# A change to a kernel

A Trainium2 kernel in raw Bass. Each change is traced through the code before it is run; then its result is given, and at the end why.

## The inputs

From the reference program:

~~~python
kernel_name = 'mk_gnn_ffn_d1_gnn_r8_b8a4d5'
~~~

The reference program's inputs, by name, type and shape:

~~~text
x: float32 [1250, 768]
src: int32 [41250]
dst: int32 [41250]
L0_gnn_W1: float32 [768, 768]
L0_gnn_att_src1: float32 [768]
L0_gnn_att_dst1: float32 [768]
L0_gnn_b1: float32 [768]
L0_gnn_W2: float32 [768, 768]
L0_gnn_att_src2: float32 [768]
L0_gnn_att_dst2: float32 [768]
L0_gnn_b2: float32 [768]
L0_ffn_Wqkv: float32 [768, 2304]
L0_ffn_Wproj: float32 [768, 768]
L0_ffn_Wrouter: float32 [768, 8]
L0_ffn_W1: float32 [8, 768, 384]
L0_ffn_W2: float32 [8, 384, 768]
L0_ffn_ln1_g: float32 [768]
L0_ffn_ln1_b: float32 [768]
L0_ffn_ln2_g: float32 [768]
L0_ffn_ln2_b: float32 [768]
~~~

## The kernel

This version passes the check below. Parts that the changes do not touch are left out, as marked.

~~~python
import math
import numpy as np
import concourse.bass as bass
from concourse import mybir
from contextlib import ExitStack
N = 1250
P = 125
T = N // P
D = 768
KD = D // 128
HALF = D // 2
EDGES = 41250
H = 12
HD = D // H
NE = 8
FF = 384
KF = FF // 128
EPS = 1e-5
SLOPE = 0.2
FAR = 1e30
CHUNKS = [(0, 418), (418, 416), (834, 416)]
GQ = 250
# ... lines 23 to 29 stand in the diff
ROW = D + NE
SKIP = 4096
CUTS = ((0, 112), (112, P))
EROWS = -(-EDGES // 128)
WR_SPLIT, GAP, BOTH, GATES, INDEX, ETILE, ADDS, LAST_TILES, W2_SLOT = range(1, 10)
COUNTS, TOKENS = range(1, 3)
WR_HI, GAP_EXP = range(1, 3)
EPS_SET, EDGES_F, VIOL, FLAG, VALUES = range(1, 6)
EDGES_T, VIOL_SUM = range(1, 3)
ERAW_CLEAR, CONSTS, ROWS, LIMITS, TABLES, HEADS_CLEAR = range(1, 7)
LEAD = 3
CHOICES = 4
ECOLS = LEAD + 3 * 128
ALL_STEPS = 1 + LEAD + EROWS + (-(1 + LEAD + EROWS)) % 8
WINDOW = 38
STARTS = tuple(round(EDGES / 128 / T * j) for j in range(T))
DIGITS = 4
PACK = -(-N // DIGITS)
MOST = 62
ROUNDER = 12582912.0
DST_AT, DST_WIDE, DSTS = (0, 14, 26, WINDOW), 14, 4
SRC_WIDE, SRCS = 4, 3
SRC_BATCHES = -(-WINDOW // SRC_WIDE)
STEPS = T * WINDOW
FIRST, PERIOD, PARTS = 0, 14, 13
TURN0, TURN, EARLY, SLOTS = FIRST + 142, 32, 12, 21
AHEAD = 20
COUNT_READY = 8
MOMENTS_DVE = tuple(range(0, T, 2))
MOMENTS_ACT = tuple(t for t in range(T) if t not in MOMENTS_DVE)
NCOLS = STARTS[T - 1] + WINDOW
ODD, LAST_ODD = min(a for a in STARTS if a % 2), max(a for a in STARTS if a % 2)
ODDS = LAST_ODD + WINDOW + 1 - ODD
FARS = 3
COUNTS_IN_ROW = DIGITS * PACK
SELF = P // DIGITS + 1
ROWS_FROM, EARLY_TILES = 5, 8
EARLY_ES = EARLY_TILES * P
SCORES = T + ROWS_FROM
SOURCES = KD + T - ROWS_FROM
def linear(t, r):
# ... lines 71 to 102 left out
class Order:
    def __init__(self, eng, sem):
        self.eng, self.sem, self.base, self.turn, self.n = eng, sem, 0, 0, 0
# ... lines 106 to 108 left out
    def wait(self):
        self.eng.wait_ge(self.sem, self.turn + (self.base + self.n))
    def loop(self, i, per):
        self.base, self.n, self.turn, self.per = self.base + self.n, 0, i * per, per
    def end(self, turns):
        assert self.n == self.per, (self.n, self.per)
        self.base, self.n, self.turn = self.base + turns * self.per, 0, 0
def build(nc, x, src, dst, gw1, gas1, gad1, gb1, gw2, gas2, gad2, gb2,
# ... lines 117 to 241 left out
    val = put("val", [P, H // 2, T, 128], f32, at=VAT)
    HEADS = put.end
    outt = put("outt", [128, H // 2, T * 128], f32, at=VAT)
# ... lines 245 to 342 left out
    with ctx:
        ps = ctx.enter_context(nc.psum_tensor("ps", [128, 8 * BANK], f32))
        sems = {}
        def sem(name):
            if name not in sems:
                sems[name] = ctx.enter_context(nc.semaphore(name))
            return sems[name]
# ... lines 350 to 455 left out
        def linear2_act(act, between):
            for t in range(T):
# ... lines 458 to 472 left out
                between(t)
# ... lines 474 to 537 left out
        def linear2_dve(dve, order):
            for t in range(T - 1):
# ... lines 540 to 547 left out
                elif t == T - 2:
# ... lines 549 to 682 left out
        def agg_pe(pe, n):
            def sums(t, u, steps=range(2 * T)):
                for i in steps:
# ... lines 686 to 753 left out
            dve.wait_ge(sem("agg_hi"), 2 * t + (2 * T * n + 2))
            dve.tensor_tensor(halves(ptlo[:, t % 2, 0:1000]), two(0, P, 500), halves(pthi[:, t % 2, 0:1000]).bitcast(f32), ALU.subtract)
            dve.tensor_tensor(ptlo[:, t % 2, 1000:N], bank(2, P, 250), pthi[:, t % 2, 1000:N].bitcast(f32), ALU.subtract)\
                .then_inc(sem("agg_lo"), 1)
        def ending(dve, order, n, t, finish):
            order.did(dve.reciprocal(zsum[:, t % 2, 5:6], wsum[:, t:t + 1]))
            dve.wait_ge(sem("agg_sum"), t + (T * n + 3))
            order.wait()
            finish(t, t % 2)
        def agg_dve(dve, order, n, before, finish, after):
            def maximum(t):
                far_max(dve, order, n, t)
                shift_sum(dve, order, n, t)
                shift(dve, order, n, t)
            def step(k):
                if k + 1 < T:
                    weigh(dve, n, k + 1)
                if 0 < k < T:
                    lower(dve, n, k)
                before(k)
                if 0 <= k - 2 < T:
                    ending(dve, order, n, k - 2, finish)
                if k + 2 < T:
                    leaky(dve, n, k + 2)
                after(k)
                if k + 3 < T:
                    maximum(k + 3)
            lower(dve, n, 0)
            maximum(1)
            leaky(dve, n, 1)
            rest2(dve, T - 1)
            score2(dve, T - 1, 1)
            slopes2(dve, order, ROWS_FROM, T)
            maximum(2)
            for k in range(T + 3):
                step(k)
            dve.wait_ge(sem("agg_w"), T * (n + 1))
        PV0 = UNITS + RING
        PAIR = 2 * UNITS
        ROUGH_AT = ((3, 5, 7, 9, 11, 13, 15, 17, 19, 21), (6, 8, 9.5, 11, 12.5, 14, 15.5, 17, 20, 21.5))
        FIRST_ROUGH_AT, FIRST_MAXIMA_AT = (2.5,) + ROUGH_AT[0][1:], 4
# ... lines 795 to 801 stand in the diff
        def first(p, e):
            return isinstance(p, int) and p == 0 and e == 0
        def maxima_bank(p, e, i):
            return (3, 7)[i] if first(p, e) else 0
        def rough_at(p, e):
            return FIRST_ROUGH_AT if first(p, e) else ROUGH_AT[e]
        def place(e, j):
            n = UNITS * e + j
            return n % 3, 2 if n < 2 else 3
        def by_pool(j):
            return j % 5 in (0, 2, 4)
        def wait_lo(eng, p, e, j):
            n = UNITS * e + j
            pool = by_pool(j)
            each = sum(by_pool(k) == pool for k in range(PAIR))
            count = sum(by_pool(k) == pool for k in range(n + 1)) - sum(by_pool(k) == pool for k in range(n + 1, 0))
            eng.wait_ge(sem("pr_lo_pool" if pool else "pr_lo"), each * p + (count + 3))
        def attention_pe(pe):
            pe.sem_inc(sem("pv"), PV0)
            def project(p, between=None, ahead=None):
                pe.wait_ge(sem("wq_lo"), p + 2)
                if not isinstance(p, int) or p > 0:
                    pe.wait_ge(sem("m_set"), 3 * p)
                for m in range(2):
                    for c, (at, n) in enumerate(CHUNKS):
                        if m:
                            pe.wait_ge(sem("raw_set"), 6 * p + c + 1)
                            if c == 2 and ahead:
                                ahead()
                        for k in range(KD):
                            last = three(pe, bank(c, 128, n), wqhi[:, m, k, :], wqlo[:, m, k, :],
                                         xthi[:, k, at:at + n], xtlo[:, k, at:at + n], k == 0, k == KD - 1)
                        last.then_inc(sem("qk_raw"), 1)
                        if m == c == 0 and between:
                            between()
            def rough(p, e, t):
                if t == 0:
                    pe.wait_ge(sem("q_lo"), 2 * p + e + 1)
                    pe.wait_ge(sem("k_hi"), 2 * p + e + 1)
                    pe.wait_ge(sem("kst_set"), 2 * p + e + 1)
                    pe.wait_ge(sem("raw_set"), 6 * p + 6)
                    if e == 1 and first(p, 0):
                        pe.wait_ge(sem("max"), T)
                    elif e == 1:
                        pe.wait_ge(sem("m_set"), 3 * p + 2)
                else:
                    pe.wait_ge(sem("max"), 20 * p + 10 * e + t)
                    if e == 0 and t == TURNED_M[1][0] and not first(p, e):
# ... lines 850 to 855 left out
                tiles, b = TURNED_M[1 - e][i], maxima_bank(p, e, i) * BANK
                pe.wait_ge(sem("max"), 20 * p + 10 * e + tiles)
                if i == 0:
                    last = pe.transpose(ps[0:tiles, b:b + P], mcol[:, e, 0:tiles], ident[0:P, 0:P])
                else:
                    for t in range(TURNED_M[1 - e][0], T):
                        at = b + (t - TURNED_M[1 - e][0]) * P
                        last = pe.transpose(ps[0:1, at:at + P], mcol[:, e, t:t + 1], ident[0:P, 0:P])
                last.then_inc(sem("m_raw"), 1)
            def scores(p, e, j):
                g, kp = j // 5, j % 5
                b, ago = place(e, j)
                if first(p, e) and j * GQ == 5 * TURNED_M[1][0] * P:
                    pe.wait_ge(sem("m_set"), 2)
                pe.wait_ge(sem("exp"), PAIR * p + (UNITS * e + j - ago + 1 + 3))
                for z in range(2):
                    kt = 2 * kp + z
                    o = ps[0:P, (3 + b) * BANK + z * GQ:(3 + b) * BANK + (z + 1) * GQ]
                    pe.matmul(o, kst[:, e, kt * P:(kt + 1) * P], qst[:, e, g * GQ:(g + 1) * GQ],
                              start=True, stop=False)
                    last = pe.matmul(o, k2[:, e, kt * P:(kt + 1) * P], q2[:, e, g * GQ:(g + 1) * GQ],
                                     start=False, stop=True)
                last.then_inc(sem("st"), 1)
            def weighted(p, e, j):
                g, kp = j // 5, j % 5
                r = (UNITS * e + j) % RING
                wait_lo(pe, p, e, j)
                if kp == 0:
                    pe.wait_ge(sem("o_row"), 2 * NG * p + (NG * e + g + 1))
                    if not (isinstance(p, int) and p == H // 2 - 1 and NG * e + g >= NG + 2):
                        pe.wait_ge(sem("o_part"), 2 * NG * p + (NG * e + g + 1))
                if j == 0:
                    pe.wait_ge(sem("v_set"), 2 * p + e + 1)
                if j == 5 and first(p, e):
                    pe.wait_ge(sem("m_set"), 2)
                b = (6 + (NG * e + g) % 2) * BANK
                for z in range(2):
                    kt = 2 * kp + z
                    hi, lo = prhi[:, r, z * GQ:(z + 1) * GQ], prlo[:, r, z * GQ:(z + 1) * GQ]
                    pe.matmul(ps[:, b:b + GQ], vhi[e][:, kt, :], hi, start=kt == 0, stop=False)
                    pe.matmul(ps[0:HD, b:b + GQ], vlo[e][:, kt, :], hi, start=False, stop=False)
                    last = pe.matmul(ps[:, b:b + GQ], vhi[e][:, kt, :], lo, start=False, stop=kt == T - 1)
                last.then_inc(sem("pv"), 1)
            def start(p, e, between=lambda j: None):
                pe.wait_ge(sem("m_set"), 1 if first(p, e) else 3 * p + (e + 2))
# ... lines 901 to 910 stand in the diff
                    if first(p, e) and at == FIRST_MAXIMA_AT:
# ... lines 912 to 935 stand in the diff
                v_half(pe, i // 2, i % 2)
            v_turn(pe, T - 1)
            v_half(pe, T // 2 - 1, 0)
            pe.wait_ge(sem("tile_lo"), 3 * T + 2)
            project(0)
            v_half(pe, T // 2 - 1, 1)
            for t in range(T):
                rough(0, 0, t)
                if t == T - 1:
                    pe.wait_ge(sem("tile_yfree"), 3 * T + 1)
                    start(0, 0)
                v_half(pe, (T + t) // 2, t % 2)
                if t == TURNED_M[1][0] - 1:
                    maxima(0, 0, 0)
            pair(0, False)
            with pe.Fori(0, H // 2 - 2) as i:
                pair(i + 1, False)
            pair(H // 2 - 1, True)
        def attention_act(act):
            def split_qk(p):
                act.wait_ge(sem("wq_in"), 32 * p + 32)
                if not isinstance(p, int) or p > 0:
                    act.wait_ge(sem("qk_raw"), 6 * p)
                act.activation(wqhi[:, :, :, :].rearrange("p m k c -> p (m k c)"),
                               wqst[:, :, :, :].rearrange("p m k c -> p (m k c)"), ACT.Copy).then_inc(sem("wq_hi"), 1)
            def set_raw(p, chunks=range(6)):
                if (not isinstance(p, int) or p > 0) and chunks[0] == 0:
                    act.wait_ge(sem("qk_split"), 2 * p)
                for j in chunks:
                    m, c = j // 3, j % 3
                    at, n = CHUNKS[c]
                    act.wait_ge(sem("qk_raw"), 6 * p + (j + 1))
                    act.activation(raw[:, m, at:at + n], bank(c, 128, n), ACT.Copy).then_inc(sem("raw_set"), 1)
            def set_k(p, e):
                r = 64 * e
                act.wait_ge(sem("raw_set"), 6 * p + 6)
                act.wait_ge(sem("q_hi"), 2 * p + e + 1)
                act.activation(kst[64 - r:128 - r, e, :], raw[r:r + 64, 1, :], ACT.Copy).then_inc(sem("kst_set"), 1)
            def set_q(p, e):
                r = 64 * e
                act.activation(q2[r:r + 64, e, :], qst[r:r + 64, e, :].bitcast(f32), ACT.Copy).then_inc(sem("q2_set"), 1)
            def set_m(p, e, i):
                r = 64 * (1 - e)
                act.wait_ge(sem("m_raw"), 3 * p + (2 * e + i + 1))
                if i == 0:
                    if e == 1 or not isinstance(p, int) or p > 0:
                        act.wait_ge(sem("m_in"), 32 * p + 16 * e)
                    tiles = TURNED_M[1 - e][0]
                    act.activation(mrow[0:tiles, :], bank(maxima_bank(p, e, i), tiles, P), ACT.Copy).then_inc(sem("m_set"), 1)
                else:
                    at = P * TURNED_M[1 - e][0]
                    act.activation(q2[r:r + 1, e, at:N], bank(maxima_bank(p, e, i), 1, N - at), ACT.Copy).then_inc(sem("m_set"), 1)
            def numerators(p, e, g):
                act.wait_ge(sem("pv"), PAIR * p + (UNITS * e + 5 * g + 5 + PV0))
                if e == g == 0:
                    act.wait_ge(sem("v_set"), 2 * p + 2)
                b = (6 + (NG * e + g) % 2) * BANK
                act.activation(outt[64 * e:64 * e + HD, ds(p, 1), g * GQ:(g + 1) * GQ].rearrange("c o q -> c (o q)"),
                               ps[0:HD, b:b + GQ], ACT.Copy).then_inc(sem("o_part"), 1)
            def exps(p, e, between):
                for j in range(UNITS):
                    n = UNITS * e + j
                    act.wait_ge(sem("st"), PAIR * p + (n + 1))
                    act.wait_ge(sem("pv"), PAIR * p + (n + 1 + PV0 - RING))
                    act.activation(prhi[:, n % RING, :], bank(3 + n % 3, P, 2 * GQ), ACT.Exp, scale=float(HD) ** -0.5)
                    wait_lo(act, p, e, j - place(e, j)[1])
                    act.activation(prob[:, n % 3, :], bank(3 + n % 3, P, 2 * GQ), ACT.Exp, scale=float(HD) ** -0.5)\
                        .then_inc(sem("exp"), 1)
                    if j in between:
                        between[j]()
            def pair(p, last):
                steps = {SET_Q_AT: lambda: set_q(p, 1), MAXIMA_AT[0][0]: lambda: set_m(p, 1, 0)}
                more = {}
                if first(p, 0):
                    steps[1] = lambda: v_out(act, T - 1)
                    steps[math.ceil(FIRST_MAXIMA_AT) + 1] = lambda: set_m(0, 0, 1)
                else:
# ... lines 1013 to 1019 stand in the diff
                    for k in range(KD):
                        (steps, more)[k // 3][5 * (k % 3) + 9] = lambda k=k: split_act(act, 3, wpst, wphi, (k,))
                for g, j in enumerate(NUM_AT[0]):
                    steps[j] = lambda g=g: numerators(p, 0, g)
                if not isinstance(p, int) or p > 0:
                    steps[4] = lambda: numerators(p - 1, 1, NG - 1)
                exps(p, 0, steps)
                if not last:
                    for g, j in enumerate(NUM_AT[1]):
                        more[j] = lambda g=g: numerators(p, 1, g)
                    set_raw(p + 1, (0,))
                    numerators(p, 0, NG - 1)
                    set_raw(p + 1, range(1, 5))
                else:
                    more[4] = lambda: numerators(p, 0, NG - 1)
                    for t in range(2):
                        more[O_HI_AT[t]] = lambda t=t: o_hi(act, t)
                exps(p, 1, more)
            act.sem_inc(sem("exp"), 3)
            act.sem_inc(sem("o_part"), 2)
            for t in range(T // 2 - 1):
                if t:
                    v_higher(act, 2 * t + 2)
                v_higher(act, 2 * t + 3)
                v_out(act, t)
                if t == 2:
                    split_qk(0)
            set_raw(0)
            set_k(0, 0)
            v_out(act, T // 2 - 1)
            set_q(0, 0)
            for t in range(T // 2, T - 1):
                if t == T - 2:
                    set_m(0, 0, 0)
                v_out(act, t)
            set_k(0, 1)
            pair(0, False)
            with act.Fori(0, H // 2 - 2) as i:
                pair(i + 1, False)
            pair(H // 2 - 1, True)
        def lower_part(eng, p, e, j, done):
            n = UNITS * e + j
# ... lines 1062 to 1071 left out
        def attention_dve(dve, order):
# ... lines 1073 to 1075 left out
            def split(p, e, step):
                r = 64 * e
                if step == 0:
                    dve.wait_ge(sem("raw_set"), 6 * p + 3)
                    if not isinstance(p, int) or p > 0:
                        dve.wait_ge(sem("st"), PAIR * p + (UNITS * e - UNITS))
                    dve.tensor_copy(qst[r:r + 64, e, :], raw[r:r + 64, 0, :]).then_inc(sem("q_hi"), 1)
                elif step == 1:
                    dve.wait_ge(sem("raw_set"), 6 * p + 6)
                    dve.tensor_copy(kst[r:r + 64, e, :], raw[r:r + 64, 1, :]).then_inc(sem("k_hi"), 1)
                elif step == 2:
# ... lines 1087 to 1096 left out
            def pv_done(p, e, g):
                dve.wait_ge(sem("pv"), PAIR * p + (UNITS * e + 5 * g + 5 + PV0))
# ... lines 1099 to 1117 left out
            def quotients(p, g, both):
# ... lines 1119 to 1123 left out
                if isinstance(p, int) and p == H // 2 - 1 and g >= len(LAST_AT):
                    last.then_inc(sem("late_rows"), 1)
            def head(p, e, other, steps, ending):
                for j in range(UNITS):
                    for at in (j - 0.5, j):
                        if other is not None and at in rough_at(p, e):
                            maximum(*other, rough_at(p, e).index(at))
                    if not by_pool(j):
                        lower_part(dve, p, e, j, "pr_lo")
                    if j in OUT_AT[e]:
                        ending(OUT_AT[e].index(j))
                    if j in steps:
                        steps[j]()
            def turn(p, both):
                steps = {LOWER_QK_AT[m]: lambda m=m: lower_qk(dve, p + 1, m) for m in range(2)}
                steps[LOWER_K2_AT] = lambda: split(p, 1, 3)
                head(p, 0, (p, 1), steps, lambda g: outputs(p, 0, g))
                for g in range(NG):
                    if g == 2:
                        outputs(p, 0, NG - 1)
                    inverse(p, g, both)
                    quotients(p, g, both)
                split(p + 1, 0, 0)
                split(p + 1, 0, 2)
                head(p, 1, (p + 1, 0), {SPLIT_AT: lambda: split(p + 1, 0, 1), SPLIT_AT + 1: lambda: split(p + 1, 0, 3)},
                     lambda g: outputs(p, 1, g))
                for step in (0, 2, 1):
                    split(p + 1, 1, step)
                outputs(p, 1, NG - 1)
            def last_turn(p):
                head(p, 0, (p, 1), {LOWER_K2_AT: lambda: split(p, 1, 3)}, lambda g: outputs(p, 0, g))
                outputs(p, 0, NG - 1)
                steps = {j: lambda g=g: inverse(p, g, True) for g, j in enumerate(LAST_AT)}
                steps.update({j + 2: lambda g=g: quotients(p, g, True) for g, j in enumerate(LAST_AT)})
                steps.update({j: lambda t=t: o_lo(dve, t) for t, j in enumerate(O_LO_AT)})
                head(p, 1, None, steps, lambda g: last_outputs(p, g))
# ... lines 1160 to 1170 left out
            turn(0, False)
            with dve.Fori(0, H // 2 - 2) as i:
                order.loop(i, NG)
                turn(i + 1, True)
            order.end(H // 2 - 2)
            last_turn(H // 2 - 1)
        def o_hi(act, t):
            if t >= 2:
                act.wait_ge(sem("o_y"), t - 1)
            act.wait_ge(sem("o_row"), NG * (H - 1) + (t // 2 + 3))
# ... lines 1181 to 1190 left out
        def o_pe(pe):
            def product(t):
                u = t % 2
                if t == 0:
                    pe.wait_ge(sem("exp"), PAIR * H // 2 + 3)
                if t == 1:
                    pe.wait_ge(sem("o_row"), NG * H + 2)
# ... lines 1198 to 1208 left out
            def turn(t):
                if t == T - 1:
                    pe.wait_ge(sem("n2_row"), T)
                else:
                    pe.wait_ge(sem("n2_row"), t + 1)
                if t >= 1:
                    pe.wait_ge(sem("rows_lo"), t)
                for k in range(KD):
                    if t == T - 1 and k == KD // 2:
                        last.then_inc(sem("tile_raw"), 1)
                        pe.wait_ge(sem("n2_row"), T + 1)
                    at = k // 3 * BANK + k % 3 * P
                    last = pe.transpose(ps[:, at:at + P], xnr[:, t % 2, k * 128:(k + 1) * 128], ident[0:P, 0:P])
                last.then_inc(sem("rows_raw"), 1)
            def route(t):
# ... lines 1224 to 1236 left out
                last.then_inc(sem("logit_raw"), 1)
            for t in range(T):
# ... lines 1239 to 1241 left out
                if t >= 1:
                    turn(t - 1)
# ... lines 1244 to 1246 left out
            turn(T - 1)
# ... lines 1248 to 1263 left out
        def experts_pe(pe):
            def turn(j):
                pe.wait_ge(sem(f"g_in{j % 4}"), 16 * (j // 4 + 1))
                pe.wait_ge(sem("rows_lo"), T + j)
                for k in range(KD):
                    at = k // 3 * BANK + k % 3 * S
                    last = pe.transpose(ps[:, at:at + S], rows(j)[:, k * 128:(k + 1) * 128], ident[:, :])
                last.then_inc(sem("rows_raw"), 1)
# ... lines 1272 to 1300 left out
            turn(0)
            keep_busy(pe, 4, 8)
            hidden(0)
            turn(1)
            turn_h(0)
            for i in range(TILES):
                if i + 1 < TILES:
                    hidden(i + 1)
                if i + 2 < TILES:
                    turn(i + 2)
# ... lines 1311 to 1318 left out
        def _(sp):
# ... lines 1320 to 1360 left out
            def row_in(t):
                if t == 0:
                    sp.wait_ge(sem("cnt_ready"), T)
                elif t == 1:
# ... lines 1365 to 1438 left out
                             mrow[0:tiles, :].bitcast(f32)).then_inc(sem("m_in"), 16)
            v_in(8)
            load_qk(0)
            v_in(9)
            m_row(0, 0)
            with sp.Fori(0, H // 2 - 1) as p:
                load_qk(p + 1)
                m_row(p, 1)
                m_row(p + 1, 0)
            def residual_in(t):
                for a, b in CUTS:
                    sp.dma_start(xain(t)[a:b, :], xa_d[t * P + a:t * P + b, :]).then_inc(sem(f"xar_in{t % 2}"), 16)
            sp.wait_ge(sem("qk_raw"), 6 * (H // 2))
            load_split_sp(sp, 3, wproj, wpst, range(4))
            m_row(H // 2 - 1, 1)
            load_split_sp(sp, 3, wproj, wpst, range(4, KD))
            residual_in(0)
            residual_in(1)
            sp.dma_start(wrst[:, :, :], wrouter.rearrange("(k r) e -> r k e", r=128)).then_inc(sem("wr_in"), 16)
            sp.wait_ge(sem("w_lo"), 4 * KD - 1)
            sp.dma_start(row2[:, 0, :], bcast(ln2g)).then_inc(sem("lnrow_in"), 16)
            sp.wait_ge(sem("w_lo"), 4 * KD)
            sp.dma_start(row2[:, 1, :], bcast(ln2b)).then_inc(sem("lnrow_in"), 16)
            leave(sp, "sync")
            enter(sp, "sync", PH_ATT)
            def w1_in(e):
                sp.dma_start(w1all[:, e, :, :], w1.rearrange("e (k r) f -> e r k f", r=128)[e, :, :, :]).then_inc(sem("w1_in"), 16)
            def second_in(e):
                sp.dma_start(w2st[:, (e + 1) % 2, :, :], w2.rearrange("e (k r) f -> e r k f", r=128)[e, :, :, :]).then_inc(sem("w2_in"), 16)
            for t in range(T):
                u = t % 2
                if t == 2:
                    second_in(0)
                if t < NE - 1:
                    w1_in(t)
                if t + 2 < T:
                    sp.wait_ge(sem("o_read"), t + 1)
                    residual_in(t + 2)
                sp.wait_ge(sem("n2_row"), t + 1 if t < T - 1 else T + 1)
                for a, b in CUTS:
# ... lines 1479 to 1491 stand in the diff
                sp.wait_ge(sem("w2_lo"), sp.value_load(upto[0:1, e - 2:e - 1], min_val=1, max_val=TILES + 1))
                second_in(e)
            for r in range(3):
                sp.wait_ge(sem(f"added{r}"), 16 * ((TILES + 2 - r) // 3))
        @block.gpsimd
        def _(pool):
            order = Order(pool, sem("pool_order"))
            order.did(pool.iota(draw[96:128, :], [[1, MOST + 384]], base=N, channel_multiplier=0))
            order.did(pool.memset(sraw[96:128, :], -1))
            order.did(pool.memset(draw[0:1, 0:MOST], -1))
            order.wait()
            pool.sem_inc(sem("set_pool"), 1)
            order.did(pool.memset(ident[:, :], 0.0))
            order.did(pool.memset(edge[:, :, 0:LEAD], -1.0))
            order.wait()
            order.did(pool.affine_select(out=ident[:, :], in_=ident[:, :], compare_op=ALU.not_equal, fill=1.0,
                                         base=0, pattern=[[-1, 128]], channel_multiplier=1))
            order.wait()
            pool.sem_inc(sem("set_pool"), 1)
            order.did(pool.iota(iota[:, :], [[1, COUNTS_IN_ROW]], base=0, channel_multiplier=0, allow_small_or_imprecise_dtypes=True))
            order.wait()
            pool.sem_inc(sem("set_pool"), 1)
            order.did(pool.memset(lohi[:, 0, :], 0.0))
            order.did(pool.memset(lohi[:, 1, :], float(2 * N)))
            order.wait()
            for j in range(1, T):
                end = STARTS[j] + WINDOW if j < T - 1 else ECOLS
                order.did(pool.memset(lohi[:, 0, STARTS[j - 1] + WINDOW:end], float(P * j)))
            for j in range(T - 1):
                order.did(pool.memset(lohi[:, 1, STARTS[j]:STARTS[j + 1]], float(P * (j + 1))))
            order.wait()
            pool.sem_inc(sem("set_pool"), 1)
            order.did(pool.iota(selfc[:, :], [[P, T]], base=0, channel_multiplier=1, allow_small_or_imprecise_dtypes=True))
            order.did(pool.memset(ones[:, :], 1.0))
            order.did(pool.tensor_copy(identb[:, :], ident[0:P, 0:P]))
            order.did(pool.memset(selfw[:, :, :], 0.0))
            for r in range(DIGITS):
                order.wait()
                order.did(pool.affine_select(out=selfw[:, :, :], in_=selfw[:, :, :], compare_op=ALU.not_equal, fill=64.0 ** r,
                                             base=-r, pattern=[[1, DIGITS], [-DIGITS, SELF]], channel_multiplier=1))
# ... lines 1532 to 1534 left out
            def set_v(p, e, part):
                values = val[:, ds(p, 1), :, HD * e:HD * (e + 1)].rearrange("p o t c -> p (o t) c")
                if part == 0:
                    pool.wait_ge(sem("pv"), PAIR * p + (UNITS * e - UNITS + PV0))
                    alone(pool)
                    pool.tensor_copy(vhi[e][:, :, 0:HD], values).then_inc(sem("v_hi"), 1)
                else:
                    pool.wait_ge(sem("v_hi"), 2 * p + (e + 1))
                    alone(pool)
                    pool.tensor_tensor(vlo[e][:, :, :], values, vhi[e][:, :, 0:HD].bitcast(f32), ALU.subtract)\
                        .then_inc(sem("v_set"), 1)
            def head(p, e, steps):
                for j in range(UNITS):
                    if by_pool(j):
                        lower_part(pool, p, e, j, "pr_lo_pool")
                    if j in steps:
                        steps[j]()
            pool.sem_inc(sem("pr_lo_pool"), 3)
            pool.wait_ge(sem("agg_sum"), 2 * T + 2)
            order.did(pool.memset(q2[:, :, :].bitcast(f32), 0.0))
            pool.wait_ge(sem("v_row"), T)
            order.did(pool.memset(k2[:, :, :].bitcast(f32), 0.0))
            order.wait()
            order.did(pool.memset(k2[64:65, 0, :].bitcast(f32), 1.0))
            order.did(pool.memset(k2[0:1, 1, :].bitcast(f32), 1.0))
            order.wait()
            pool.sem_inc(sem("set_pool"), 1)
            def first_values(a, b):
                order.wait()
                order.did(pool.tensor_copy(vhi0[:, a:b, 0:HD], val[:, 0, a:b, 0:HD]))
                order.wait()
                alone(pool)
                order.did(pool.tensor_tensor(vlo0[:, a:b, :], val[:, 0, a:b, 0:HD], vhi0[:, a:b, 0:HD].bitcast(f32), ALU.subtract))
                order.wait()
            def last_values():
                pool.wait_ge(sem("tile_yfree"), 3 * T + 2)
                first_values(T - 1, T)
                pool.sem_inc(sem("v_hi"), 1)
                pool.sem_inc(sem("v_set"), 1)
            def ones_set():
                order.did(pool.memset(vhi1[:, :, HD:].bitcast(f32), 1.0))
                order.wait()
                set_v(0, 1, 0)
            pool.wait_ge(sem("tile_raw"), 3 * T + 2)
            order.did(pool.memset(vhi0[:, :, HD:].bitcast(f32), 1.0))
            pool.wait_ge(sem("tile_yfree"), 3 * T + 1)
            first_values(0, T - 1)
            def turn(p, steps):
                head(p, 0, steps)
# ... lines 1584 to 1591 stand in the diff
            head(H // 2 - 1, 1, more)
            leave(pool, "gpsimd")
            enter(pool, "gpsimd", PH_ATT)
            order.did(pool.iota(iota8[:, :], [[1, NE]], base=0, channel_multiplier=0, allow_small_or_imprecise_dtypes=True))
            order.did(pool.iota(iotap[:, :, :], [[1, S], [0, 2]], base=0, channel_multiplier=0, allow_small_or_imprecise_dtypes=True))
            order.did(pool.memset(reach[:, :, 0:1], 1.0))
            order.did(pool.iota(iotat[:, :, :], [[S, TILES], [0, 2]], base=0, channel_multiplier=0, allow_small_or_imprecise_dtypes=True))
            order.did(pool.iota(iotaf[:, :], [[1, TILES]], base=0, channel_multiplier=0, allow_small_or_imprecise_dtypes=True))
            order.did(pool.iota(slotid[:, :], [[S, TILES]], base=0, channel_multiplier=1, allow_small_or_imprecise_dtypes=True))
            order.did(pool.iota(token[:, :], [[P, T]], base=1, channel_multiplier=1, allow_small_or_imprecise_dtypes=True))
            order.did(pool.iota(twice[:, :], [[2 * P, T]], base=1, channel_multiplier=2, allow_small_or_imprecise_dtypes=True))
            order.did(pool.iota(thr[:, :], [[S, T]], base=0, channel_multiplier=0, allow_small_or_imprecise_dtypes=True))
            order.did(pool.memset(zmask[:, :, :], 1.0))
            order.did(pool.memset(ecol[:, 7, :], 1.0))
            order.did(pool.iota(ecol[:, 6, :].rearrange("p (a b) -> p a b", b=2), [[0, NE // 2], [-1, 2]], base=1, channel_multiplier=0,
                                allow_small_or_imprecise_dtypes=True))
            order.did(pool.affine_select(out=tri[:, :], in_=ones[:, 0:P], compare_op=ALU.is_gt, fill=0.0,
                                         base=0, pattern=[[1, P]], channel_multiplier=-1))
            order.wait()
            order.did(pool.memset(zmask[:, :, 0:1], 0.0))
            order.wait()
            pool.sem_inc(sem("route_consts"), 1)
            for t in range(T):
                u = t % 2
                pool.wait_ge(sem("o_read"), t + 1)
                pool.dma_start(out[t * P:(t + 1) * P, :], accr[:, u, :], accum_op=ALU.add).then_inc(sem(f"sum_out{u}"), 16)
            def gather(j):
                if j >= 4:
                    pool.wait_ge(sem("rows_raw"), T + j - 3)
                    pool.wait_ge(sem("gslot"), j - 3)
                pool.indirect_dma_start(out=rows(j), out_offset=None, in_=xg_d[:, :],
                                        in_offset=bass.IndirectOffsetOnAxis(ap=index[:, 0, j:j + 1], axis=0))\
                    .then_inc(sem(f"g_in{j % 4}"), 16)
            def add(j):
                pool.wait_ge(sem("y_row2"), j + 1)
                if j >= 1:
                    pool.wait_ge(sem(f"added{(j - 1) % 3}"), 16 * ((j - 1) // 3 + 1))
                pool.indirect_dma_start(out=out[:, :], out_offset=bass.IndirectOffsetOnAxis(ap=index[:, 1, j:j + 1], axis=0),
                                        in_=results(j), in_offset=None, compute_op=ALU.add,
                                        bounds_check=N - 1, oob_is_err=False)\
# ... lines 1632 to 1656 left out
        def _(pe):
# ... lines 1658 to 1721 left out
            def tile_all(j):
                pe.wait_ge(sem("cnt_read"), j + 1)
                for h in range(DIGITS):
# ... lines 1725 to 1727 left out
                    def turn(r, first, last):
                        for u in range(8):
                            pe.wait_ge(sem("ohg_ready"), r * 8 + (ALL_STEPS * c + u + 1))
                            pe.matmul(bank(3, P, PACK), ohdg[:, u % 4, :], ohsg[:, u % 4, :],
                                      start=first and u == 0, stop=last and u == 7).then_inc(sem("ohg_free"), 1)
                    turn(0, True, False)
                    with pe.Fori(1, ALL_STEPS // 8 - 1) as r:
                        turn(r, False, False)
                    turn(ALL_STEPS // 8 - 1, False, True)
# ... lines 1737 to 1782 left out
        def _(act):
# ... lines 1784 to 1937 left out
            def last_hi():
                act.wait_ge(sem("logit_raw"), T - 1)
# ... lines 1940 to 1945 left out
            def y_hi(t):
                act.wait_ge(sem("rows_raw"), t + 1)
                if t >= 1:
                    act.wait_ge(sem("logit_raw"), t)
# ... lines 1950 to 1971 left out
            def split_w2(j):
# ... lines 1973 to 1978 left out
                act.wait_ge(sem("w2_in"), act.value_load(etile[0:1, j:j + 1], min_val=0, max_val=NE - 1) * 16 + 16)
# ... lines 1980 to 2015 left out
            for i in range(TILES):
                if i + 2 < TILES:
                    split_w1(i + 2)
                elif i + 1 < TILES:
# ... lines 2020 to 2031 left out
        def _(dve):
# ... lines 2033 to 2118 left out
            def tile_all(j):
                for h in range(DIGITS):
                    c = DIGITS * j + h
                    nodes = iota[:, :].rearrange("p (c four) -> p c four", four=DIGITS)[:, :, h]
                    def turn(r, first):
                        for u in range(8):
                            dve.wait_ge(sem("ohg_free"), r * 8 + (ALL_STEPS * c + u + 5))
                            if first and u == 0:
                                s_col = d_col = selfc[:, j:j + 1]
                            else:
                                q = r * 8 + (u - 1)
                                s_col, d_col = edge[:, 0, ds(q, 1)], edge[:, 1, ds(q, 1)]
                            dve.tensor_scalar(ohdg[:, u % 4, :], iota[:, j * P:(j + 1) * P], d_col, None, ALU.is_equal)
                            dve.tensor_scalar(ohsg[:, u % 4, :], nodes, s_col, None, ALU.is_equal).then_inc(sem("ohg_ready"), 1)
                    turn(0, True)
                    with dve.Fori(1, ALL_STEPS // 8) as r:
                        turn(r, False)
# ... lines 2136 to 2139 left out
            def first_layer(near):
                for g in range(SCHEDULE):
# ... lines 2142 to 2199 left out
                    for t in range(T):
# ... lines 2201 to 2208 left out
                        if g == turn_at(t + 1, 9):
                            ending(dve, order, 0, t, finish1)
# ... lines 2211 to 2323 left out
            for t in range(2, T):
# ... lines 2325 to 2327 left out
                elif t == T - 2:
# ... lines 2329 to 2372 left out
            def top(t):
                dve.wait_ge(sem("logit_raw"), t + 1)
# ... lines 2375 to 2439 left out
            tiles, cum, first, limit = (ecol[:, c, :] for c in range(4))
# ... lines 2441 to 2457 left out
            order.did(dve.tensor_tensor(first, cum, tiles, ALU.subtract))
# ... lines 2459 to 2461 left out
            order.did(dve.scalar_tensor_tensor(rank[:, :, :], over_t(first), float(S), rank[:, :, :], ALU.mult, ALU.add))
# ... lines 2463 to 2485 left out
            order.did(dve.scalar_tensor_tensor(limit, first, float(S), amount.rearrange("p e o -> p (e o)"), ALU.mult, ALU.add))
# ... lines 2487 to 2580 left out
~~~

## The check

Each version is built for the chip and then run in the instruction-level simulator with its race detector on. The run must end, and the outputs must be finite and agree with the reference within bounds. A version can fail by a data race, a semaphore race, a deadlock, NaN or inf, wrong values, a read of memory that it has not written, or a refusal by the build. The simulator fills memory that was never written with NaN and refuses most reads of bytes that still belong to an earlier tile. The race detector takes semaphore waits and drains, with what follows from them, as order. Queue order serves between TensorE's matmuls and transposes, except in the row-tile case below; on another engine it does not order a compute instruction's write after an earlier compute instruction's read, whatever the distance. It also counts as data races, when nothing orders them, two engines on one PSUM bank and 32-partition quadrant, reads included; two matmuls from different row tiles of one tiling mode into one bank and quadrant; and two Pool instructions in which different Q7 cores both read or both write the same 16 partitions, the cores being counted from each operand's start partition. A wait on an engine's compute instruction covers its earlier compute instructions. Most reads of SBUF or PSUM bytes last written under another tensor's name are refused, padding included.

## Change 1, to the kernel above

~~~diff
--- before.py
+++ after.py
@@ -23,7 +23,7 @@
 NG = N // GQ
 UNITS = NG * T // 2
 RING = 5
-LAG = 3
+LAG, BEGUN = 4, 3
 BANK = 512
 S = 128
 TILES = (2 * N + NE * (S - 1)) // S
@@ -795,7 +795,7 @@
         OUT_AT = ((9, 13, 19, 23), (8, 14, 19, 23))
         MAXIMA_AT = ((23,), (18.5, 23))
         TURNED_M = ((T,), (8, T))
-        NUM_AT = ((8, 13, 18, 22), (9, 13, 18, 22))
+        NUM_AT = ((8, 13, 18, 24), (9, 13, 18, 24))
         O_HI_AT, O_LO_AT = (18, 21), (20, 24)
         LAST_AT = (1, 5, 10)
         SPLIT_AT, SET_K_AT, SET_Q_AT, SPLIT_QK_AT, LOWER_QK_AT, LOWER_K2_AT = 2, (0, 3), 7, 9, (12, 14), 17
@@ -901,10 +901,10 @@
                 pe.wait_ge(sem("m_in"), 32 * p + (16 * e + 16))
                 pe.wait_ge(sem("qk_split"), 2 * p + (e + 1))
                 pe.wait_ge(sem("q2_set"), 2 * p + (e + 1))
-                for j in range(LAG):
+                for j in range(BEGUN):
                     scores(p, e, j)
                     between(j)
-            def head(p, e, other):
+            def head(p, e, other, ending=None):
                 def aside(at):
                     if other is not None and at in rough_at(p, e):
                         rough(*other, rough_at(p, e).index(at))
@@ -912,24 +912,27 @@
                         maxima(0, 0, 1)
                     if other is not None and at in MAXIMA_AT[e]:
                         maxima(*other, MAXIMA_AT[e].index(at))
-                for j in range(LAG, UNITS):
+                for j in range(BEGUN, UNITS):
                     scores(p, e, j)
                     aside(j - 0.5)
-                    weighted(p, e, j - LAG)
+                    if j >= LAG:
+                        weighted(p, e, j - LAG)
+                    elif ending:
+                        weighted(*ending, UNITS - LAG + j)
                     aside(j)
             def tail(p, e, js=range(UNITS - LAG, UNITS)):
                 for j in js:
                     weighted(p, e, j)
             def pair(p, last):
-                head(p, 0, (p, 1))
+                head(p, 0, (p, 1), None if first(p, 0) else (p - 1, 1))
                 if not last:
-                    tail(p, 0, (UNITS - 3, UNITS - 2))
+                    tail(p, 0, range(UNITS - LAG, UNITS - 1))
                     project(p + 1, lambda: tail(p, 0, (UNITS - 1,)), lambda: start(p, 1))
                     head(p, 1, (p + 1, 0))
                     start(p + 1, 0, lambda j: weighted(p, 1, UNITS - LAG + j))
                 else:
                     start(p, 1, lambda j: weighted(p, 0, UNITS - LAG + j))
-                    head(p, 1, None)
+                    head(p, 1, None, (p, 0))
                     tail(p, 1)
             for i in range(T - 2):
                 v_turn(pe, i + 1)
@@ -1013,7 +1016,7 @@
                     steps[SET_K_AT[0]] = lambda: set_k(p, 1)
                 if not last:
                     steps[6 if first(p, 0) else SPLIT_QK_AT] = lambda: split_qk(p + 1)
-                    more = {LAG - 1: lambda: set_raw(p + 1, (5,)), SET_K_AT[1]: lambda: set_k(p + 1, 0),
+                    more = {BEGUN - 1: lambda: set_raw(p + 1, (5,)), SET_K_AT[1]: lambda: set_k(p + 1, 0),
                             SET_Q_AT: lambda: set_q(p + 1, 0), math.ceil(MAXIMA_AT[1][0]): lambda: set_m(p + 1, 0, 0),
                             MAXIMA_AT[1][1]: lambda: set_m(p + 1, 0, 1)}
                 else:
@@ -1479,13 +1482,13 @@
                     sp.dma_start(xg_d[t * P + a:t * P + b, 0:D], xnr[a:b, u, :]).then_inc(sem(f"xg_out{u}"), 16)
             sp.wait_ge(sem("o_read"), T)
             w1_in(NE - 1)
+            sp.wait_ge(sem("logit_raw"), T)
+            sp.wait_ge(sem("w2_in"), 16)
+            second_in(1)
             for u in range(2):
                 sp.wait_ge(sem(f"xg_out{u}"), 16 * T)
             sp.wait_ge(sem("route_dve"), GATES)
             sp.dma_start(xg_d.rearrange("(t p) c -> p t c", p=P)[:, :, D:ROW], gate[:, :, :]).then_inc(sem("gates_out"), 16)
-            sp.wait_ge(sem("logit_raw"), T)
-            sp.wait_ge(sem("w2_in"), 16)
-            second_in(1)
             sp.wait_ge(sem("route_dve"), LAST_TILES)
             for e in range(2, NE):
                 sp.wait_ge(sem("w2_in"), 16 * e)
@@ -1584,8 +1587,8 @@
                 head(p, 1, {0: lambda: set_v(p + 1, 0, 0), 5: lambda: set_v(p + 1, 0, 1)})
             turn(0, {0: last_values, 2: ones_set, 5: lambda: set_v(0, 1, 1)})
             with pool.Fori(0, H // 2 - 2) as i:
-                turn(i + 1, {0: lambda: set_v(i + 1, 1, 0), 5: lambda: set_v(i + 1, 1, 1)})
-            steps, more = {0: lambda: set_v(H // 2 - 1, 1, 0), 5: lambda: set_v(H // 2 - 1, 1, 1)}, {}
+                turn(i + 1, {2: lambda: set_v(i + 1, 1, 0), 5: lambda: set_v(i + 1, 1, 1)})
+            steps, more = {2: lambda: set_v(H // 2 - 1, 1, 0), 5: lambda: set_v(H // 2 - 1, 1, 1)}, {}
             for k in range(KD):
                 (steps, more)[k // 3][5 * (k % 3) + 10] = lambda k=k: split_pool(pool, 3, wpst, wphi, wplo, (k,))
             head(H // 2 - 1, 0, steps)
~~~

### Trace

1. The diff, hunk by hunk.
- `LAG, BEGUN = 4, 3` replaces `LAG = 3`. `RING = 5`, `NG = 5`, `UNITS = 25`, `PAIR = 50` and `PV0 = 30` stay.
- `NUM_AT` moves numerator group 3 from exp 22 to exp 24 (ACT; PSUM banks 6 and 7; `o_part`).
- `start` begins `BEGUN` score units. PE `head` starts at j=3, weighs j-4 from j=4, and at j=3 weighs one unit of `ending` (`pv`, `prhi`, `prlo`).
- `pair` passes `ending` and lengthens the first tail to 21, 22, 23.
- ACT `more` keys chunk 5 of `set_raw` on `BEGUN - 1` = 2.
- SP issues `second_in(1)` (`w2st` slot 0, `w2_in`) before the `xg_out` and `GATES` waits.
- Pool `set_v(p, 1, 0)` moves from step 0 to step 2 (`vhi[1]`, `v_hi`).

2. Is every unit weighed once, in order?
- Pair 0: `start(0, 0)` does scores 0-2. The head at j=3 has `ending` None; j=4..24 weighs 0..20. The tail weighs 21-23, and `project` weighs 24 after its first chunk.
- Head e=1: `start(p, 1)` does scores 0-2, j=3 weighs nothing, j=4..24 weighs 0..20. `start(p+1, 0, ...)` weighs 21, 22, 23.
- Pair p+1, head 0, j=3: `weighted(*ending, UNITS - LAG + j)` = `weighted(p, 1, 24)`.
- Last pair: `start(p, 1, ...)` weighs (p,0,21..23), head 1 at j=3 weighs (p,0,24), then 0..20, and `tail(p, 1)` weighs 21-24.
The sequence has no gap or repeat, so the counting of `pv` stays in unit order. `p - 1` in the loop is an expression of the kind `numerators(p - 1, 1, NG - 1)` already uses.

3. Does a lag of 4 fit a ring of 5? ACT waits `pv >= PAIR*p + n + 1 + 30 - 5`. For n=5 that is 31, which is unit 0 weighed. PE issues unit 0 at j=4, before `scores(5)`. In general exp n needs unit n-5, issued in iteration n-1, and exp n itself needs `scores(n)`, issued in iteration n. `scores(j)` needs exp j-3, which needs unit j-8. No cycle forms, and slot n%5 is overwritten only after its last read.

4. The joint between pairs: can j=3 of head (p,0) stall? `scores(p,0,3)` needs exp 0. Exp 0 needs unit 45 of the previous pair (j=20, weighed at j=24 there) and the low part of unit 48, which DVE made inside its previous head. Then `weighted(p-1,1,24)` needs a low part by Pool (24%5=4), from Pool's previous head. Exp 4 needs `pv` of that unit, and `scores(4)` follows it. DVE's `outputs(p-1, 1, NG - 1)` waits on the same unit, with the splits for (p,1) already before it. The rough product at 3 comes after this weighting and needs `k_hi`, `q_lo` and `kst_set`; the printed DVE order puts the splits first, and ACT's `set_k(p, 1)` at step 0 needs `q_hi` only. Closed.

5. The joint in the last pair: DVE runs `outputs(p, 0, NG - 1)` before head 1, while PE now weighs (p,0,24) only after score unit 28. Could DVE hold up score 28? It needs exp 25, whose `wait_lo` reaches unit 22 (Pool). `start(p, 1)` needs `m_set` (ACT step 23), `m_in` (SP's `m_row(p, 1)`), `q2_set` (step 7) and `qk_split` (DVE step 17), all earlier. Weighted 23 uses a low part DVE made at j=23. So DVE is released. ACT's `more[4]` numerators come after exp 29, which already needs unit 24. No deadlock.

6. The joint at `project`: `weighted(p,0,24)` comes after chunk 0; ACT does `set_raw(p + 1, (0,))`, then `numerators(p, 0, 4)`, then chunks 1-4. PE reaches m=1, c=0 only after weighting 24. At m=1, c=2, `ahead()` issues scores 25-27. ACT runs exps 25-27 and then `more[2]` takes chunk 5. With `BEGUN - 1` = 2 the key matches the three begun units; the old expression with LAG=4 would have given 3, colliding with `SET_K_AT[1]` = 3.

7. Numerators and outputs against the later weighting.
- Group 0 at exp 8 or 9 needs unit 4, issued at PE j=8; group 1 at 13 needs unit 9 at j=13; group 2 at 18 needs unit 14 at 18; group 3 at 24 needs unit 19 at 23. Each comes in the same iteration as a score ACT has already consumed.
- DVE `OUT_AT[1]` at 8 needs unit 4. DVE first does the maximum keyed 8, whose product is `aside(8)`, after `weighted(4)`. Key 13 in `OUT_AT[0]` is alike, and 23 needs unit 19 at PE 23.
- In reverse, `weighted(20)` at j=24 waits `o_part` for group 2 (exp 18); head 1's unit 0 at its j=4 waits group 3 (exp 24 of head 0). The two `o_part` credits of `act.sem_inc(sem("o_part"), 2)` give this count.
- Dictionary keys: 24 meets none of 23, 19, 14, 9, 7 or 21.

8. PSUM in the first pair: `maxima(0, 0, 1)` writes bank 7 at aside 4. `v_out` of the last tile runs on ACT step 1, and its bank is in left-out lines. Was a delayed `weighted(0)` guarding it? `weighted(0)` waits `v_set`, which `last_values` raises after `tile_yfree` 3T+2. It now sits at j=4, still before `aside(4)`. `weighted(5)`, the first in bank 7, is now at j=9 and keeps `m_set` 2; ACT sets it at step 5. Rough at 2.5 preceded `weighted(0)` already.

9. Pool's move: `set_v(p, 1, 0)` waits `pv >= PAIR*p + 30`, every unit of the previous pair, including 24 at PE j=3. At step 2 Pool has lowered units 0 and 2; unit 2 needs exp 2, which needs no unit beyond 47. PE's weighting at j=3 needs exp 0 and, as in step 4, a low part from Pool's previous head. So the wait is met, and `vhi[1]` is rewritten after its last reader. `numerators(p,0,0)` needs `v_set` 2p+2, raised at Pool step 5, which depends on exp 5 and earlier. ACT asks after exp 8. Keys 10, 15 and 20 do not meet 2.

10. `second_in(1)` earlier: it writes slot `(1+1)%2` = 0 while `second_in(0)` used slot 1. `w2_in` is waited to 16 before the second DMA, so the warning of the Trainium skill's DMA page about two DMAs sharing a semaphore does not apply. Experts 2 and later still wait 16*e. SP still waits `logit_raw` T, which PE's routing raises, and nothing in routing needs the gates DMA. What leaves the cover is `xg_out` and `GATES`. Whether slot 0 lies on `xnr`, `gate` or routing scratch is in left-out lines. The two waits carried along with the DMA are its stated hazards: `logit_raw` T would have been redundant after `GATES`, since `top(t)` waits `logit_raw` t+1, which hints that the routing operands are the old owner. No overlap is shown.

11. Weighing: all printed counts close, with no cycle, no early overwrite and no changed operand shape. The riskiest new access is the earlier write of `w2st` slot 0, closed on the printed lines by `sp.wait_ge(sem("logit_raw"), T)`; after it, the j=3 `ending` unit, closed by exp's `pv` wait. The forecast is a pass, with the unseen layout as the residual doubt.

Verdict before the run: it passes the check (chance of passing: 82 in 100).

### Result

The version passed the check.

## Why change 1 passed

A near version deadlocked:

~~~text
DeadlockException: Deadlock detected!
simulate(): machine quiescent with 12 timeline(s) still parked — deadlock:
  Core 0: PE waits for DVE, DVE waits for PE.
  The program has branches, so an instruction said to be still to come may never run.
  Core 0: PE is stuck at I-10218 (Matmult, kernel.py:852): max (Sem203) is 30 and must be >= 31. DVE I-26976 (TensorReduce, kernel.py:1098) would add 1, but DVE is stuck at it; 29 more instructions would add to it.
[cut]
~~~

From that version to this one:

~~~diff
--- before.py
+++ after.py
@@ -897,14 +897,13 @@
                     last = pe.matmul(ps[:, b:b + GQ], vhi[e][:, kt, :], lo, start=False, stop=kt == T - 1)
                 last.then_inc(sem("pv"), 1)
-            def start(p, e, between=None):
+            def start(p, e, between=lambda j: None):
                 pe.wait_ge(sem("m_set"), 1 if first(p, e) else 3 * p + (e + 2))
                 pe.wait_ge(sem("m_in"), 32 * p + (16 * e + 16))
                 pe.wait_ge(sem("qk_split"), 2 * p + (e + 1))
                 pe.wait_ge(sem("q2_set"), 2 * p + (e + 1))
-                for j in range(LAG if between else BEGUN):
+                for j in range(BEGUN):
                     scores(p, e, j)
-                    if between:
-                        between(j)
-            def head(p, e, other, begun):
+                    between(j)
+            def head(p, e, other, ending=None):
                 def aside(at):
                     if other is not None and at in rough_at(p, e):
@@ -914,9 +913,11 @@
                     if other is not None and at in MAXIMA_AT[e]:
                         maxima(*other, MAXIMA_AT[e].index(at))
-                for j in range(begun, UNITS):
+                for j in range(BEGUN, UNITS):
                     scores(p, e, j)
                     aside(j - 0.5)
                     if j >= LAG:
                         weighted(p, e, j - LAG)
+                    elif ending:
+                        weighted(*ending, UNITS - LAG + j)
                     aside(j)
             def tail(p, e, js=range(UNITS - LAG, UNITS)):
@@ -924,13 +925,13 @@
                     weighted(p, e, j)
             def pair(p, last):
-                head(p, 0, (p, 1), BEGUN if first(p, 0) else LAG)
+                head(p, 0, (p, 1), None if first(p, 0) else (p - 1, 1))
                 if not last:
                     tail(p, 0, range(UNITS - LAG, UNITS - 1))
                     project(p + 1, lambda: tail(p, 0, (UNITS - 1,)), lambda: start(p, 1))
-                    head(p, 1, (p + 1, 0), BEGUN)
+                    head(p, 1, (p + 1, 0))
                     start(p + 1, 0, lambda j: weighted(p, 1, UNITS - LAG + j))
                 else:
                     start(p, 1, lambda j: weighted(p, 0, UNITS - LAG + j))
-                    head(p, 1, None, LAG)
+                    head(p, 1, None, (p, 0))
                     tail(p, 1)
             for i in range(T - 2):
~~~

The easiest break is rough product 0 of head (p,1). `ROUGH_AT[0]` begins at 3, and `head` issues rough products only through `aside`, so the loop must still visit j=3. `for j in range(BEGUN, UNITS):` with BEGUN=3 does so. At j=3, `weighted(*ending, UNITS - LAG + j)` weighs unit 24 of the previous head, so the longer lag needs no later start.

The near version ran four units in `start` when `between` was given, then called `head(p, 0, (p, 1), BEGUN if first(p, 0) else LAG)`. From pair 1 on the loop began at j=4; its first asides are 3.5 and 4, so rough product 0 was not issued. Pair 0 began at 3 and kept its 2.5.

The message fits. At p=1, e=1, t=1, `pe.wait_ge(sem("max"), 20 * p + 10 * e + t)` asks for 31. Twenty maxima of pair 0 and ten of head (1,0) give 30. DVE stands at the reduce that would make the 31st, likely waiting for the product PE skipped; that wait is left out. The rule comes from the code: a step keyed to a loop index happens only if the loop visits that index.

On a chip. No chip run of this version is shown, and a pass in the simulator leaves that open.

The trace in hindsight. The forecast was right. Steps 2 to 5 did most of the work: unit order, the ring, and the joints where `ending` is weighed. One phrase was too narrow: step 4 says that `set_k(p, 1)` needs `q_hi` only, but the printed `set_k` also waits `raw_set` 6p+6, which ACT itself raised in the pair before, so the conclusion stands. Recounted: unit 0 gives `pv` 31 for exp 5, exp 0 of a pair needs unit 45, and `set_v` waits for all 50p earlier units.

The weak place is step 4. It takes "The rough product at 3" as issued and does not ask whether `head` still reaches aside 3, the risk the near run exposes; step 11 ranks `w2st` highest instead. Steps 8 and 10 rested partly on left-out lines, and the routing-operand hint in step 10 was a guess. The pass settles the `w2st` overlap doubt for the simulator only.

To carry over. When a change splits the first trips off a software-pipelined loop or moves its start, list every side step keyed to a loop index and check that some trip still reaches each key, on both the producing and consuming engine.
